# A change to a kernel

A Trainium2 kernel in raw Bass. Each change is traced through the code before it is run; then its result is given, and at the end why.

## The inputs

From the reference program:

~~~python
kernel_name = 'mk_prb_d1_jaxref_r8_94a32c'
~~~

The reference program's inputs, by name, type and shape:

~~~text
L0_attn_x: float32 [4, 1024, 128]
L0_attn_Wq: float32 [128, 128]
L0_attn_Wk: float32 [128, 64]
L0_attn_Wv: float32 [128, 64]
L0_attn_memory: float32 [64, 64]
L0_attn_memory_norm: float32 [64]
L0_attn_memory_weight: float32 [1]
L0_ffn_gw1: float32 [32, 128]
L0_ffn_gb1: float32 [32]
L0_ffn_gw2: float32 [8, 32]
L0_ffn_gb2: float32 [8]
L0_ffn_qWm: float32 [128, 128]
L0_ffn_qU: float32 [8, 128, 16]
L0_ffn_qS: float32 [8, 16]
L0_ffn_qV: float32 [8, 16, 128]
L0_ffn_qb: float32 [128]
L0_ffn_kWm: float32 [128, 128]
L0_ffn_kU: float32 [8, 128, 16]
L0_ffn_kS: float32 [8, 16]
L0_ffn_kV: float32 [8, 16, 128]
L0_ffn_kb: float32 [128]
L0_ffn_vWm: float32 [128, 128]
L0_ffn_vU: float32 [8, 128, 16]
L0_ffn_vS: float32 [8, 16]
L0_ffn_vV: float32 [8, 16, 128]
L0_ffn_vb: float32 [128]
L0_ffn_oWm: float32 [128, 128]
L0_ffn_oU: float32 [8, 128, 16]
L0_ffn_oS: float32 [8, 16]
L0_ffn_oV: float32 [8, 16, 128]
L0_ffn_ob: float32 [128]
~~~

## The kernel

This version passes the check below. Parts that the changes do not touch are left out, as marked.

~~~python
import concourse.bass as bass
from concourse import mybir
from contextlib import ExitStack
FP32 = mybir.dt.float32
BF16 = mybir.dt.bfloat16
ALU = mybir.AluOpType
ACT = mybir.ActivationFunctionType
AX = mybir.AxisListType
def attention_mix_kernel(nc, x, w_attn, w_main, u_t, v_er, s_er, b_qkv, b_o, g_w1, g_b1, g_w2, g_b2,
                         mem_aug, mem_w, ident_in, before_in, out):
    B, S, D = x.shape
    E = g_w2.shape[1]
    GH = g_w1.shape[1]
    HD = 8
    NH = D // HD
    T = S // 128
    J = 4
    HG = NH // J
    RG = 2 * HG
    RU = 2 * RG
    NG = B * RG
    NU = 2 * NG
    HQ = S // 2
    ST = HQ // 128
    GC = J * HD
    MW = D // 2 + 1
    SCALE = float(HD) ** -0.5
    EPS = 1e-5
    PARTS = 3
    KR = 6 * HD
    Q_RUNS = [(0, 3, 0), (3, 2, 0), (5, 1, 0)]
    K_RUNS = [(0, 3, 0), (3, 2, 1), (5, 1, 2)]
    LOADS = 2 * (len(Q_RUNS) + len(K_RUNS))
    SHIFTS = 8
    JOB = 16 * PARTS
    q_parts = nc.dram_tensor("q_parts", (NG, J, PARTS, HD, S), BF16, kind="Internal").ap()
    k_parts = nc.dram_tensor("k_parts", (NG, J, PARTS, HD, S), BF16, kind="Internal").ap()
    ctx = ExitStack()
    with ctx:
        def sb(name, shape, dt=FP32):
            return ctx.enter_context(nc.sbuf_tensor(name, shape, dt))
        def sem(name):
            return ctx.enter_context(nc.semaphore(name))
# ... lines 44 to 58 left out
        before = sb("before", [1, E, E])
        bn_st = sb("bn_st", [128, B * T, 6])
        bn_mv = sb("bn_mv", [128, B * T, 2])
        rstd = sb("rstd", [128, 3, B * T])
# ... lines 63 to 67 left out
        gate_h = sb("gate_h", [GH, 2 * GH])
# ... lines 69 to 91 left out
        v_now = sb("v_now", [128, 2, T, J, 32])
        exp_q = sb("exp_q", [128, 2, 2, S], BF16)
        exp_k = sb("exp_k", [128, 2, J, S], BF16)
        max_q = sb("max_q", [128, 2, J, S], BF16)
        max_k = sb("max_k", [128, 2, 2, S], BF16)
# ... lines 97 to 99 left out
        p_exp = sb("p_exp", [128, 2, J, HQ])
# ... lines 101 to 106 left out
        psum = ctx.enter_context(nc.psum_tensor("psum", [128, 8 * 512], FP32))
        def bank(n, k=1):
            return psum[:, n * 512:(n + k) * 512]
        x_first = sem("x_first")
        x_rest = sem("x_rest")
        w_first = sem("w_first")
        w_loaded = sem("w_loaded")
        init_step = sem("init_step")
        init_done = sem("init_done")
        ln_step = sem("ln_step")
        ln_done = sem("ln_done")
        ones_step = sem("ones_step")
        w_scaled = sem("w_scaled")
        pow_in = sem("pow_in")
        pow_out = sem("pow_out")
        xn_ready = sem("xn_ready")
        to_act = sem("to_act")
        act_took = sem("act_took")
# ... lines 125 to 144 left out
        first_split = sem("first_split")
        split_step = sem("split_step")
        first_stored = sem("first_stored")
        q_stored = sem("q_stored")
        k_stored = sem("k_stored")
        x_step = sem("x_step")
        max_loaded = sem("max_loaded")
        exp_loaded = sem("exp_loaded")
        shift_loaded = sem("shift_loaded")
        v_staged = sem("v_staged")
        scores_ready = sem("scores_ready")
        exp_done = sem("exp_done")
        pv_done = sem("pv_done")
        pv_evac = sem("pv_evac")
        ring_full = sem("ring_full")
        ring_free = sem("ring_free")
        maxima_turned = sem("maxima_turned")
        maxima_taken = sem("maxima_taken")
# ... lines 163 to 175 left out
        ACT_TAKES = 14
        GATE_STEPS = 12
        TAKE = {"x": 1, "q": 3, "k": 5, "v": 7}
        def take(name, part):
            return TAKE[name] + part % 2 + 6 * (part // 2)
        LEAD = T + T // 2 + 1
        FIRST, LAST = -LEAD, NU * T
        PERIOD = 4 * T
        ROW = RU * T
        LOOP_FROM = T
        ROUNDS = (LAST - LEAD - LOOP_FROM) // PERIOD
        LOOP_TO = LOOP_FROM + ROUNDS * PERIOD
        END = LAST + T // 2
        RR = ROW // PERIOD
        WORK = 2 * PERIOD
        def has_max(s):
            return 0 <= s + LEAD < LAST
        def has_scores(s):
            return 0 <= s < LAST
        def has_pv(s):
            return 0 <= s - 1 < LAST
        def has_shift(s):
            return s % T == 2 * T - LEAD and 0 <= s // T + 1 < NU
        def has_out(s):
            return s % T == 2 and 0 <= s // T - 1 < NU
        entry, entries_before, n = {}, {}, 0
        for s in range(FIRST, END):
            entries_before[s] = n
            for kind in ("max", "max2"):
                if has_max(s):
                    entry[kind, s] = n
                    n += 1
        n_entries = n
        PER_ROUND = entries_before[LOOP_FROM + PERIOD] - entries_before[LOOP_FROM]
        def pv_bank(unit):
            return bank(6 + unit % 2)
        def slot(e):
            return bank(2 + 2 * (e % 2), 2)
        def fixed(base, step):
            return base
        TENSOR = {5: ("x", 0), 6: ("x", 1), 7: ("hidden", 0), 12: ("logits", 0), 13: ("q", 0), 14: ("q", 1),
                  15: ("k", 0), 20: ("gates", 0), 21: ("k", 1), 22: ("v", 0), 23: ("v", 1), 29: ("memory", 0),
                  30: ("memory", 1), 31: ("memory", 2), 37: ("memory", 3), 38: ("weights", 0), 39: ("q", 2),
                  45: ("q", 3), 46: ("k", 2), 47: ("k", 3), 53: ("v", 2), 54: ("v", 3), 55: ("turn", 0),
                  61: ("turn", 1), 62: ("out", 0), 63: ("out", 1)}
        TENSOR_0 = {-13: ("hidden", 0), -12: ("logits", 0), -10: ("memory", 0), -9: ("memory", 1),
                    -8: ("memory", 2), -7: ("memory", 3), -5: ("gates", 0), -3: ("weights", 0), -2: ("q", 2),
                    -1: ("q", 3), 4: ("k", 2), 5: ("k", 3), 6: ("v", 2), 7: ("v", 3)}
        VECTOR = {0: [[("norm", 0)], []], 1: [[("norm", 1)], []], 4: [[("norm", 2)], [("norm", 3)]],
                  7: [[("hidden", 0)], []], 12: [[("gate", 1)], [("gate", 2)]], 13: [[("gate", 3)], [("gate", 4)]],
                  14: [[("gate", 5)], [("gate", 6)]], 15: [[("gate", 7)], [("gate", 8)]],
                  16: [[("gate", 9)], [("gate", 10)]], 17: [[("gate", 11)], [("gate", 12)]],
                  18: [[], [("gate", 13)]], 20: [[("gates", 0)], []], 21: [[("elu", 0)], []],
                  22: [[("elu", 1)], []], 23: [[("ug", 0), ("ug", 1)], [("ug", 2), ("ug", 3)]],
                  29: [[("memory", 0)], []], 30: [[("memory", 1)], []], 31: [[("memory", 2)], []],
                  37: [[("memory", 3)], []], 38: [[("weights", 0)], []], 48: [[("share", 0)], []],
                  49: [[("share", 1)], []], 51: [[("share", 2)], []], 52: [[("share", 3)], []],
                  62: [[("out", 0)], []], 63: [[("out", 1)], []]}
        VECTOR_0 = {-13: [[("hidden", 0)], []], -12: [[("gate", 1), ("elu", 0)], [("gate", 2)]],
                    -11: [[("gate", 3), ("elu", 1)], [("gate", 4)]], -10: [[("memory", 0), ("gate", 5)], [("gate", 6)]],
                    -9: [[("memory", 1), ("gate", 7)], [("gate", 8)]],
                    -8: [[("memory", 2), ("gate", 9)], [("gate", 10)]],
                    -7: [[("memory", 3), ("gate", 11)], [("gate", 12)]], -6: [[("gate", 13)], []],
                    -5: [[("gates", 0)], []], -4: [[("ug", 0), ("ug", 1), ("ug", 2), ("ug", 3)], []],
                    -3: [[("weights", 0)], []]}
        SCALAR = {13: [("gate exp", 0)], 16: [("neg", 0)], 18: [("tanh", 0)], 19: [("exp", 0)], 40: [("gather", 0)],
                  41: [("gather", 1)], 43: [("gather", 2)], 44: [("gather", 3)]}
        SCALAR_0 = {-11: [("gate exp", 0)]}
        OF_OUTPUT = ("turn", "out", "share", "gather")
        def first_row(b):
            return isinstance(b, int) and b == 0
        def wanted(work, b, o):
            return (o if work[0] in OF_OUTPUT else b) is not None
        def tensor_work(m, b, o):
            work = (TENSOR_0 if first_row(b) else TENSOR).get(m)
            return work if work and wanted(work, b, o) else None
        def stream(eng, substep, last):
            def rounds(count, index):
                with eng.Fori(0, count) as i:
                    for s in range(LOOP_FROM, LOOP_FROM + PERIOD):
                        substep(s, lambda base, step: index(i) * step + base, None, None, None)
            def work(b, o, at):
                for m in range(WORK):
                    substep(LOOP_FROM + m, at, m, b, o)
            for s in range(FIRST, LOOP_FROM):
                substep(s, fixed, s, 0, None)
            work(1, None, fixed)
            rounds(RR - 2, lambda i: i + 2)
            with eng.Fori(1, B - 1) as b:
                work(b + 1, b - 1, lambda base, step: b * (RR * step) + base)
                rounds(RR - 2, lambda i: b * RR + i + 2)
            done = (B - 1) * RR
            work(None, B - 2, lambda base, step: base + done * step)
            rounds(ROUNDS - done - 2, lambda i: i + (done + 2))
            for s in range(LOOP_TO, END):
                substep(s, fixed, None, None, None)
            last()
        def load_operand(eng, dst, slot_no, parts, group, runs, done):
            for h in range(2):
                rows = parts[group].rearrange("(p h) c d s -> h (c d) p s", h=2)[h]
                for block, count, part in runs:
                    at = 64 * h + HD * block
                    cols = slice(h, J, 2) if dst.shape[2] == J else slice(0, 2)
                    eng.dma_start(dst[at:at + HD * count, slot_no, cols, :],
                                  rows[HD * part:HD * (part + count)]).then_inc(done, 16)
        def store_parts(eng, k, b, done):
            for c, part in enumerate((part_hi[:, k, :], part_mid[:, k % 2, :], part_lo[:, k % 2, :])):
                dst, at = ((q_parts, c), (k_parts, PARTS - 1 - c))[k % 2]
                first = b * RG + (k // 2) * HG
                groups = slice(first, first + HG) if isinstance(b, int) else bass.ds(first, HG)
                eng.dma_start(dst[groups, :, at, :, :].rearrange("g j d s -> (g j) d s"), part).then_inc(done, 16)
        WEIGHTS = [(w_m[:, :, :], w_main), (u_sb[:, :, :], u_t), (v_sb[:, :, :], v_er), (s_sb[:, :], s_er),
# ... lines 288 to 292 left out
        def _(sp):
            for b in range(B):
                sp.dma_start(x_all[:, b * T:(b + 1) * T, :],
                             x[b].rearrange("(t p) d -> p t d", p=128)).then_inc(x_rest if b else x_first, 16)
            for k in range(2):
                sp.wait_ge(first_split, k + 1)
                store_parts(sp, k, 0, first_stored)
            sp.wait_ge(first_stored, 2 * JOB)
            sp.wait_ge(init_done, 7)
            for g in range(2):
                load_operand(sp, max_q, g, q_parts, g, Q_RUNS, max_loaded)
                load_operand(sp, max_k, g, k_parts, g, K_RUNS, max_loaded)
                if g == 0:
                    load_operand(sp, exp_q, 0, q_parts, 0, Q_RUNS, exp_loaded)
                    load_operand(sp, exp_k, 0, k_parts, 0, K_RUNS, exp_loaded)
            def place_shift(unit, g, at):
                sp.wait_ge(maxima_taken, at(unit + 1, 8))
                half = unit % 2
                for c, src in enumerate((shift_hi, shift_lo)):
                    for h in range(2):
                        row = 64 * h + KR + c
                        for p in range(2):
                            first = (2 * h + p) * ST
                            sp.dma_start(exp_q[row:row + 1, g % 2, p, half * HQ:(half + 1) * HQ],
                                         src[first:first + ST, half, :]).then_inc(shift_loaded, 16)
            place_shift(0, 0, fixed)
            def group(g, at):
                if g + 1 < NG:
                    sp.wait_ge(scores_ready, at(8 * T * g + 1, 32 * T))
                    load_operand(sp, exp_q, (g + 1) % 2, q_parts, at(g + 1, 4), Q_RUNS, exp_loaded)
                    load_operand(sp, exp_k, (g + 1) % 2, k_parts, at(g + 1, 4), K_RUNS, exp_loaded)
                place_shift(2 * g + 1, g, at)
                if g + 2 < NG:
                    sp.wait_ge(ring_full, at(entry["max", 2 * T * (g + 1) - LEAD] + 1, 2 * PER_ROUND))
                    if (g + 2) % HG == 0:
                        sp.wait_ge(q_stored, at(JOB * ((g + 2) // HG), JOB))
                        sp.wait_ge(k_stored, at(JOB * ((g + 2) // HG), JOB))
                    load_operand(sp, max_q, g % 2, q_parts, at(g + 2, 4), Q_RUNS, max_loaded)
                    load_operand(sp, max_k, g % 2, k_parts, at(g + 2, 4), K_RUNS, max_loaded)
                if g + 1 < NG:
                    place_shift(2 * g + 2, g + 1, at)
            group(0, fixed)
            turns = (NG - 3) // HG
            with sp.Fori(0, turns) as i:
                for g in range(1, 1 + HG):
                    group(g, lambda base, step: i * step + base)
            for g in range(1 + turns * HG, NG):
                group(g, fixed)
            for h in range(2):
                sp.wait_ge(out_summed, 2 * (B - 1) + h + 1)
                sp.dma_start(out[B - 1, h * HQ:(h + 1) * HQ].rearrange("(t p) d -> p t d", p=128),
                             mixed[:, h * ST:(h + 1) * ST, :]).then_inc(last_stored, 16)
            sp.wait_ge(last_stored, 32)
            sp.wait_ge(out_stored, 16 * (B - 1))
        @block.gpsimd
        def _(pool):
            pool.memset(half_power[:, :], -0.5).then_inc(init_step, 1)
            pool.wait_ge(init_step, 1)
            for part in (slice(0, T), slice(T, B * T)):
                pool.wait_ge(pow_in, 2 if part.start else 1)
                pool.tensor_tensor(rstd[:, 0, part], rstd[:, 1, part], half_power[:, part],
                                   ALU.pow).then_inc(pow_out, 1)
                if part.start:
                    break
                pool.memset(gate_h[:, :], 0.0).then_inc(init_done, 1)
                pool.memset(max_q[:, :, :, :].bitcast(FP32), 0.0).then_inc(init_done, 1)
                pool.memset(max_k[:, :, :, :].bitcast(FP32), 0.0).then_inc(init_done, 1)
                pool.memset(exp_q[:, :, :, :].bitcast(FP32), 0.0).then_inc(init_done, 1)
                pool.memset(v_now[:, :, :, :, :], 0.0).then_inc(init_step, 1)
                pool.wait_ge(init_step, 2)
                pool.memset(v_now[:, :, :, :, HD:HD + 1], 1.0).then_inc(init_done, 1)
            def split(k, b):
                q_or_k = (q_stored, k_stored)[k % 2]
                pool.wait_ge(hi_ready, b * 4 + (k + 1))
                pool.tensor_tensor(rest[:, :], full[:, k, :], part_hi[:, k, :], ALU.subtract)
                if isinstance(b, int) and b == 0:
                    pool.wait_ge(first_stored, 2 * JOB)
                else:
                    pool.wait_ge(q_or_k, b * (2 * JOB) + (k // 2 - 1) * JOB)
                pool.tensor_tensor(part_mid[:, k % 2, :], full[:, k, :], part_hi[:, k, :],
                                   ALU.subtract).then_inc(split_step, 1)
                n = 2 * k - 3
                pool.wait_ge(split_step, b * 8 + n)
                pool.tensor_tensor(part_lo[:, k % 2, :], rest[:, :], part_mid[:, k % 2, :],
                                   ALU.subtract).then_inc(split_step, 1)
                pool.wait_ge(split_step, b * 8 + (n + 1))
                pool.tensor_tensor(pass_on[:, 0:1], half_power[0:1, 0:1], half_power[0:1, 0:1], ALU.add)
                store_parts(pool, k, b, q_or_k)
            def add_memory(b):
                am = a_mem.rearrange("p t a c -> p t (a c)")
                pool.wait_ge(memory_taken, b * 4 + 4)
                pool.tensor_tensor(am, am, ob_row[:, :].unsqueeze(1).to_broadcast([128, T, D]),
                                   ALU.add).then_inc(x_step, 1)
                here = x_all[:, bass.ds(b * T, T), :]
                pool.wait_ge(x_step, b * 2 + 1)
                pool.wait_ge(w_loaded, 16 * len(WEIGHTS))
                pool.tensor_tensor(here, here, am, ALU.add).then_inc(x_step, 1)
            def mix(o):
                pool.wait_ge(mix_ready, o + 1)
                pool.wait_ge(x_step, o * 2 + 2)
                pool.wait_ge(w_loaded, 16 * len(WEIGHTS))
                pool.tensor_tensor(mixed[:, :, :], mixed[:, :, :], x_all[:, bass.ds(o * T, T), :],
                                   ALU.add).then_inc(x_mixed, 1)
            def store_out(o):
                pool.wait_ge(out_summed, o * 2 + 2)
                pool.tensor_tensor(pass_on[:, 1:2], half_power[0:1, 0:1], half_power[0:1, 0:1], ALU.add)
                pool.dma_start(out[o].rearrange("(t p) d -> p t d", p=128), mixed[:, :, :]).then_inc(out_stored, 16)
# ... lines 400 to 416 left out
        def _(act):
            act.dma_start(ident[:, :], ident_in).then_inc(w_first, 16)
            act.dma_start(w_a[:, :, :], w_attn).then_inc(w_first, 16)
            for dst, src in WEIGHTS:
                act.dma_start(dst, src).then_inc(w_loaded, 16)
            act.wait_ge(w_loaded, 16 * len(WEIGHTS))
            nc.scalar.activation(mw[:, 1:2], mw[:, 0:1], ACT.Exp, scale=-1.0).then_inc(gate_exp, 1)
            def empty(name, part, b, src):
                n = take(name, part)
                half = slice((part % 2) * HQ, (part % 2 + 1) * HQ)
                branch = part // 2
                if n == 3 and not first_row(b):
                    act.wait_ge(q_stored, b * (2 * JOB) - JOB)
                    act.wait_ge(k_stored, b * (2 * JOB) - JOB)
                    act.wait_ge(elu_ready, b)
                act.wait_ge(to_act, b * ACT_TAKES + n)
                if name == "x":
                    nc.scalar.activation(xnt[:, half], src, ACT.Identity,
                                         accum_out=pooled[:, part:part + 1]).then_inc(act_took, 1)
                elif name == "v":
                    tiles = slice((part % 2) * ST, (part % 2 + 1) * ST)
                    heads = v_all[:, bass.ds((b % 2) * RG + branch * HG, HG), tiles, :, :].rearrange(
                        "p g t j d -> p t g (j d)")
                    nc.scalar.activation(heads, src.rearrange("p (t g c) -> p t g c", t=ST, g=HG),
                                         ACT.Identity).then_inc(act_took, 1)
                else:
                    k = 2 * branch + (name == "k")
                    off = bias[:, k % 2:k % 2 + 1] if branch else 0.0
                    nc.scalar.activation(full[:, k, half], src, ACT.Identity, bias=off).then_inc(act_took, 1)
            def round_hi(name, part, b):
                k = 2 * (part // 2) + (name == "k")
                half = slice((part % 2) * HQ, (part % 2 + 1) * HQ)
                act.wait_ge(act_took, b * ACT_TAKES + take(name, part))
                done = nc.scalar.activation(part_hi[:, k, half], full[:, k, half], ACT.Identity)
                if part % 2:
                    done.then_inc(hi_ready, 1)
            def prepare(name, part, b, o):
                if name == "gate exp":
                    act.wait_ge(gate_step, b * GATE_STEPS + 2)
                    nc.scalar.activation(gate_e[:, :], logits[:, :], ACT.Exp,
                                         bias=gate_s[:, 0:1]).then_inc(gate_exp, 1)
                elif name == "neg":
                    act.wait_ge(act_took, b * ACT_TAKES + take("q", 1))
                    nc.scalar.activation(elu_a[:, :], full[:, 0, :], ACT.Relu, scale=-1.0).then_inc(neg_ready, 1)
                elif name == "tanh":
                    act.wait_ge(neg_ready, b + 1)
                    nc.scalar.activation(elu_t[:, :], elu_a[:, :], ACT.Tanh, scale=-0.5)
                elif name == "exp":
                    if not first_row(b):
                        act.wait_ge(x_step, b * 2)
                    nc.scalar.activation(elu_e[:, :], elu_a[:, :], ACT.Exp, scale=-1.0).then_inc(tanh_ready, 1)
                elif name == "gather":
                    gather(part, o)
# ... lines 470 to 475 left out
            def empty_turned(h, o, src):
                act.wait_ge(ct_ready, o * 2 + (h + 1))
                nc.scalar.activation(ctx_t[:, h * HQ:(h + 1) * HQ], src, ACT.Identity,
                                     bias=bias[:, 2:3]).then_inc(ct_evac, 1)
            def stage_v(g, at):
                nc.scalar.activation(v_now[:, g % 2, :, :, 0:HD], v_all[:, at(g, 2) % (2 * RG), :, :, :],
                                     ACT.Identity).then_inc(v_staged, 1)
            def last():
                o = B - 1
                act.wait_ge(elu_ready, B)
                for hg in range(HG):
                    act.wait_ge(heads_taken, o * RU + RU // 2 + 2 * hg + 2)
                    gather(hg, o)
                for h in range(2):
                    empty_turned(h, o, bank(2 + h))
            def substep(s, at, m, b, o):
                unit = s // T - 1
                work = tensor_work(m, b, o)
                for j in range(J):
                    if has_scores(s):
                        if j == 0 and s >= 2:
                            act.wait_ge(pv_done, at(s - 1, PERIOD))
                        n = J * s + j
                        act.wait_ge(scores_ready, at(n + 1, J * PERIOD))
                        nc.scalar.activation(p_exp[:, s % 2, j, :], bank(n % 2), ACT.Exp,
                                             scale=SCALE).then_inc(exp_done, 1)
                    if j == 1:
                        if s % (2 * T) == 2 and 0 <= s < LAST - 2 * T:
                            stage_v(s // (2 * T) + 1, at)
                        if work and work[0] in TAKE:
                            empty(*work, b, pv_bank(s // T + 1))
# ... lines 507 to 514 left out
                if s % T == 0 and 0 <= unit < NU:
                    act.wait_ge(pv_done, at(s, PERIOD))
                    nc.scalar.activation(pv_sb[:, unit % 2, :], bank(6 + unit % 2),
                                         ACT.Identity).then_inc(pv_evac, 1)
            for n, name in enumerate(("x", "q", "k")):
                for h in range(2):
                    empty(name, h, 0, bank(2 + 2 * n + h))
                    if n:
                        round_hi(name, h, 0)
            for name in ("neg", "tanh", "exp"):
                prepare(name, 0, 0, None)
            for h in range(2):
                empty("v", h, 0, bank(h))
            act.wait_ge(act_took, 8)
            act.wait_ge(init_done, 7)
            stage_v(0, fixed)
            stream(act, substep, last)
        @block.tensor
        def _(pe):
            def taken(name, part, b, o):
                if name in TAKE:
                    pe.wait_ge(act_took, b * ACT_TAKES + take(name, part))
                elif name == "hidden":
                    pe.wait_ge(hidden_ready, b + 1)
                elif name == "logits":
# ... lines 540 to 548 left out
                elif name == "out":
                    pe.wait_ge(out_summed, o * 2 + (part + 1))
            def prepare(name, part, b, o, dst):
                h, branch = part % 2, part // 2
                if name == "x":
# ... lines 554 to 557 left out
                elif name in ("q", "k"):
# ... lines 559 to 561 left out
                    w = (w_now if branch else w_a)[:, int(name == "k"), :]
                    nc.tensor.matmul(dst, w, xnt[:, h * HQ:(h + 1) * HQ], start=True, stop=True).then_inc(to_act, 1)
                elif name == "v":
                    w = (w_now if branch else w_a)[:, 2, :]
# ... lines 566 to 607 left out
                elif name == "out":
                    pe.wait_ge(ct_evac, o * 2 + (h + 1))
                    for t in range(ST):
                        rows = slice((h * ST + t) * 128, (h * ST + t + 1) * 128)
                        last = nc.tensor.matmul(dst[:, t * 128:(t + 1) * 128], ctx_t[:, rows], wo_all[:, o, :],
                                                start=True, stop=True)
                    last.then_inc(moe_ready, 1)
            def last():
                pe.wait_ge(ring_free, n_entries)
                for name in ("turn", "out"):
                    for h in range(2):
                        prepare(name, h, None, B - 1, bank((2 if name == "turn" else 4) + h))
            def claim(e, at):
                if e >= 2:
                    pe.wait_ge(ring_free, at(e - 1, PER_ROUND))
            def substep(s, at, m, b, o):
                unit, kt = s // T, s % T
                def before(*places):
                    for place in places:
# ... lines 627 to 646 left out
                def turn_maxima():
                    last_max = entry["max2", (unit + 2) * T - 1 - LEAD]
                    if unit >= 1:
                        pe.wait_ge(heads_taken, at(unit, 4))
                    pe.wait_ge(ring_free, at(last_max + 1, PER_ROUND))
                    nc.tensor.matmul(pv_bank(unit + 1)[0:16, 0:128], neg_max[:, (unit + 1) % 2, :], ident[:, :],
                                     start=True, stop=True).then_inc(maxima_turned, 1)
                def scores(j):
                    n = J * s + j
                    if n >= 2:
                        pe.wait_ge(exp_done, at(n - 1, J * PERIOD))
                    g, half = unit // 2, unit % 2
                    if kt == 0 and j == 0:
                        if half == 0:
                            pe.wait_ge(exp_loaded, at(16 * LOADS * (g + 1), 32 * LOADS))
                        pe.wait_ge(shift_loaded, at(16 * SHIFTS * (unit + 1), 64 * SHIFTS))
                    nc.tensor.matmul(bank(n % 2), exp_k[:, g % 2, j, kt * 128:(kt + 1) * 128],
                                     exp_q[:, g % 2, j // 2, half * HQ:(half + 1) * HQ],
                                     start=True, stop=True).then_inc(scores_ready, 1)
                def pv():
                    q = s - 1
                    u, t = q // T, q % T
                    pe.wait_ge(exp_done, at(J * s, J * PERIOD))
                    if t == 0 and before(*range(m - 2, m - 2 - T // 2, -1) if m is not None else ()):
                        taken(*before(*range(m - 2, m - 2 - T // 2, -1)), b, o)
                    if t == 0 and u % 2 == 0:
                        pe.wait_ge(v_staged, at(u // 2 + 1, 2))
                    for j in range(J):
                        last = nc.tensor.matmul(bank(6 + u % 2)[32 * j:32 * j + 32, :],
                                                v_now[:, (u // 2) % 2, t, j, :], p_exp[:, q % 2, j, :],
                                                start=(t == 0), stop=(t == T - 1))
                    last.then_inc(pv_done, 1)
                def maxima(h, kind):
                    e = entry[kind, s]
                    mu, mt = (s + LEAD) // T, (s + LEAD) % T
                    mg, half, p, t = mu // 2, mu % 2, mt // ST, mt % ST
                    claim(e, at)
                    if half == 0 and mt == 0 and kind == "max":
                        pe.wait_ge(max_loaded, at(16 * LOADS * max(mg + 1, 2), 32 * LOADS))
                    q0 = half * HQ + t * 128
                    for c in range(2):
                        mm = nc.tensor.matmul(slot(e)[:, c * HQ:(c + 1) * HQ],
                                              max_q[:, mg % 2, 2 * p + h, q0:q0 + 128],
                                              max_k[:, mg % 2, p, c * HQ:(c + 1) * HQ], start=True, stop=True)
                    mm.then_inc(ring_full, 1)
                if has_scores(s):
# ... lines 693 to 712 left out
            for n, name in enumerate(("x", "q", "k", "v")):
                for h in range(2):
                    prepare(name, h, 0, None, bank((2 + 2 * n + h) % 8))
            pe.wait_ge(act_took, 8)
            stream(pe, substep, last)
        @block.vector
        def _(dve):
            def statistics(part, k):
                for t in range(part.start, part.stop):
                    last = nc.vector.bn_stats(bn_st[:, t, :], x_all[:, t, :])
                last.then_inc(ln_step, 1)
                dve.wait_ge(ln_step, 5 * k + 1)
                for t in range(part.start, part.stop):
                    last = nc.vector.bn_aggr(bn_mv[:, t, :], bn_st[:, t, :])
                last.then_inc(ln_step, 1)
                dve.wait_ge(ln_step, 5 * k + 2)
                first, var, tmp = (rstd[:, i, part] for i in range(3))
                nc.vector.tensor_scalar(var, bn_mv[:, part, 1], EPS, None, ALU.add).then_inc(pow_in, 1)
                dve.wait_ge(pow_out, k + 1)
                nc.vector.tensor_tensor(tmp, first, first, ALU.mult).then_inc(ln_step, 1)
                dve.wait_ge(ln_step, 5 * k + 3)
                nc.vector.tensor_tensor(tmp, tmp, var, ALU.mult).then_inc(ln_step, 1)
                dve.wait_ge(ln_step, 5 * k + 4)
                nc.vector.tensor_scalar(tmp, tmp, -0.5, 1.5, ALU.mult, ALU.add).then_inc(ln_step, 1)
                dve.wait_ge(ln_step, 5 * k + 5)
                nc.vector.tensor_tensor(first, first, tmp, ALU.mult).then_inc(ln_done, 1)
                dve.wait_ge(ln_done, k + 1)
            def normalise(j, b):
                for t in (2 * j, 2 * j + 1):
                    last = nc.vector.tensor_scalar(xn[:, t, :], x_all[:, b * T + t, :], bn_mv[:, b * T + t, 0:1],
                                                   rstd[:, 0, bass.ds(b * T + t, 1)], ALU.subtract, ALU.mult)
                if j % 2:
                    last.then_inc(xn_ready, 1)
            dve.wait_ge(x_first, 16)
            statistics(slice(0, T), 0)
            for j in range(T // 2):
                normalise(j, 0)
            nc.vector.memset(exp_k[:, :, :, :].bitcast(FP32), 0.0).then_inc(ones_step, 1)
            dve.wait_ge(ones_step, 1)
            for h in range(2):
                nc.vector.memset(exp_k[64 * h + 32:64 * h + 64, :, h:J:2, :], 1.0).then_inc(init_done, 1)
            first_rest = mixed[:, :, :].rearrange("p t d -> p (t d)")
            for k in range(2):
                dve.wait_ge(hi_ready, k + 1)
                if k:
                    dve.wait_ge(first_split, 1)
                nc.vector.tensor_tensor(first_rest, full[:, k, :], part_hi[:, k, :],
                                        ALU.subtract).then_inc(first_step, 1)
                dve.wait_ge(first_step, 2 * k + 1)
                nc.vector.tensor_copy(part_mid[:, k, :], first_rest).then_inc(first_step, 1)
                dve.wait_ge(first_step, 2 * k + 2)
                nc.vector.tensor_tensor(part_lo[:, k, :], first_rest, part_mid[:, k, :],
                                        ALU.subtract).then_inc(first_split, 1)
            dve.wait_ge(x_rest, 16 * (B - 1))
            statistics(slice(T, B * T), 1)
            dve.wait_ge(w_loaded, 16 * len(WEIGHTS))
            nc.vector.tensor_scalar(gw1[:, :], gw1[:, :], 1.0 / S, None, ALU.mult).then_inc(w_scaled, 1)
            dve.wait_ge(gate_exp, 1)
            nc.vector.tensor_scalar(mw[:, 1:2], mw[:, 1:2], 1.0, None, ALU.add).then_inc(w_scaled, 1)
            dve.wait_ge(w_scaled, 2)
            nc.vector.reciprocal(mw[:, 2:3], mw[:, 1:2]).then_inc(w_scaled, 1)
            dve.wait_ge(w_scaled, 3)
            nc.vector.tensor_scalar(mw[:, 3:4], mw[:, 2:3], -1.0, 1.0, ALU.mult, ALU.add).then_inc(w_scaled, 1)
            dve.wait_ge(w_scaled, 4)
            weighted = mem_sb[:, :].rearrange("p (a c) -> p a c", a=2)[:, :, 0:MW - 1]
            nc.vector.tensor_scalar(weighted, weighted, mw[:, 2:3], None, ALU.mult).then_inc(w_scaled, 1)
            def gate(i, b):
                if i == 1:
                    dve.wait_ge(logits_full, b + 1)
# ... lines 782 to 815 left out
            def gate_bank(b):
                return (-12 if first_row(b) else LOOP_FROM + 12) // T + 1
            def prepare(name, part, b, o, src):
                if name == "norm":
                    normalise(part, b)
                elif name == "hidden":
                    if first_row(b):
                        dve.wait_ge(init_done, 7)
                    dve.wait_ge(hidden_full, b + 1)
                    nc.vector.tensor_scalar(gate_h[:, 0:1], src[0:GH, 0:1], gb1[:, 0:1], 0.0, ALU.add,
                                            ALU.max).then_inc(hidden_ready, 1)
                elif name == "gate":
                    gate(part, b)
                elif name == "gates":
                    dve.wait_ge(gates_full, b + 1)
                    nc.vector.tensor_scalar(gs[:, :], s_sb[:, :], src[:, 192:193], None,
                                            ALU.mult).then_inc(scale_taken, 1)
                elif name == "ug":
                    if part == 0:
                        dve.wait_ge(scale_taken, b + 1)
                    last = nc.vector.tensor_scalar(ug[:, part, :], u_sb[:, part, :], gs[:, part:part + 1], None,
                                                   ALU.mult)
                    if part == 3:
                        last.then_inc(ug_ready, 1)
                elif name == "elu" and part == 0:
                    dve.wait_ge(tanh_ready, b + 1)
                    nc.vector.scalar_tensor_tensor(elu_t[:, :], elu_e[:, :], 1.0, elu_t[:, :], ALU.add,
                                                   ALU.mult).then_inc(elu_step, 1)
                elif name == "elu":
                    dve.wait_ge(elu_step, b + 1)
                    nc.vector.scalar_tensor_tensor(elu_a[:, :], full[:, 0, :], 0.0, elu_t[:, :], ALU.max,
                                                   ALU.add).then_inc(elu_ready, 1)
                elif name == "memory":
                    num = src.rearrange("p (t n) -> p t n", t=2)[:, :, 0:2 * MW].rearrange(
                        "p t (a c) -> p t a c", a=2)
                    dve.wait_ge(memory_full, b * 4 + (part + 1))
                    nc.vector.reciprocal(mem_inv[:, part, :, :], num[:, :, :, MW - 1]).then_inc(memory_inv, 1)
                    dve.wait_ge(memory_inv, b * 4 + (part + 1))
                    nc.vector.tensor_tensor(a_mem[:, part * 2:(part + 1) * 2, :, :], num[:, :, :, 0:MW - 1],
                                            mem_inv[:, part, :, :].unsqueeze(3).to_broadcast([128, 2, 2, MW - 1]),
                                            ALU.mult).then_inc(memory_taken, 1)
                elif name == "weights":
                    dve.wait_ge(weights_full, b + 1)
                    nc.vector.tensor_tensor(wo_all[:, b, :], src[:, 3 * D:4 * D], w_m[:, 3, :], ALU.add)
                    nc.vector.tensor_tensor(w_now[:, :, :], src[:, 0:3 * D].rearrange("p (w o) -> p w o", w=3),
                                            w_m[:, 0:3, :], ALU.add).then_inc(weights_ready, 1)
                elif name == "share":
                    if part == 0 and not first_row(o):
                        dve.wait_ge(out_stored, o * 16)
                    last = nc.vector.tensor_scalar(
                        mixed[:, :, part * GC:(part + 1) * GC].rearrange("p (h t) c -> p h t c", h=2),
                        ctx_all[:, bass.ds((o % 2) * RU + 2 * part, 2), :, :], mw[:, 3:4], None, ALU.mult)
                    if part == HG - 1:
                        last.then_inc(mix_ready, 1)
                elif name == "out":
                    dve.wait_ge(x_mixed, o + 1)
                    dve.wait_ge(moe_ready, o * 2 + (part + 1))
                    rows = mixed[:, part * ST:(part + 1) * ST, :]
                    nc.vector.tensor_tensor(rows, src.rearrange("p (t d) -> p t d", t=ST), rows,
                                            ALU.add).then_inc(out_summed, 1)
            def last():
                for h in range(2):
                    prepare("out", h, None, B - 1, bank(4 + h))
            def substep(s, at, m, b, o):
# ... lines 880 to 889 left out
                def maximum(h, kind):
                    e = entry[kind, s]
                    mu, mt = (s + LEAD) // T, (s + LEAD) % T
                    col = 8 * h + mt
                    dve.wait_ge(ring_full, at(e + 1, PER_ROUND))
                    nc.vector.tensor_reduce(neg_max[:, mu % 2, col:col + 1], slot(e), AX.X, ALU.max,
                                            negate=True).then_inc(ring_free, 1)
                if has_out(s):
                    heads = pv_bank(unit - 1).rearrange("p (t j c) -> p t j c", t=ST, j=J)
                    dve.wait_ge(heads_turned, at(unit, 4))
                    nc.vector.reciprocal(sum_inv[:, (unit - 1) % 2, :, :], heads[:, :, :, HD]).then_inc(inv_done, 1)
                if has_max(s):
                    maximum(0, "max")
# ... lines 903 to 915 left out
                    nc.vector.tensor_copy(shift_hi[:, (unit + 1) % 2, :], turned).then_inc(hi_done, 1)
                    dve.wait_ge(hi_done, at(unit + 2, 4))
                    nc.vector.tensor_tensor(shift_lo[:, (unit + 1) % 2, :], turned, shift_hi[:, (unit + 1) % 2, :],
                                            ALU.subtract).then_inc(maxima_taken, 1)
                if has_max(s):
                    maximum(1, "max2")
            stream(dve, substep, last)
def kernel(**inputs):
    import numpy as np
    import concourse.bacc as bacc
    from concourse.bass_utils import run_bass_kernel_spmd as run
    a = {k.replace("L0_", ""): np.ascontiguousarray(v) for k, v in inputs.items()}
    ws = ("q", "k", "v", "o")
    E, D, R = a["ffn_qU"].shape
    kv = a["attn_Wk"].shape[1]
    hd = 8
    def twice(w):
        return np.repeat(w.reshape(D, kv // hd, hd), 2, axis=1).reshape(D, D)
    mem = np.zeros((D, 2 * (kv + 1)), np.float32)
    for i in range(2):
        mem[i * kv:(i + 1) * kv, i * (kv + 1):i * (kv + 1) + kv] = a["attn_memory"]
        mem[i * kv:(i + 1) * kv, i * (kv + 1) + kv] = a["attn_memory_norm"]
    arrays = {
        "x": a["attn_x"],
        "w_attn": np.stack([a["attn_Wq"], twice(a["attn_Wk"]), twice(a["attn_Wv"])], axis=1),
        "w_main": np.stack([a[f"ffn_{w}Wm"].T for w in ws], axis=1),
        "u_t": np.stack([a[f"ffn_{w}U"].transpose(0, 2, 1).reshape(E * R, D) for w in ws], axis=1),
        "v_er": np.stack([a[f"ffn_{w}V"].reshape(E * R, D) for w in ws], axis=1),
        "s_er": np.stack([a[f"ffn_{w}S"].reshape(E * R) for w in ws], axis=1),
        "b_qkv": np.stack([a[f"ffn_{w}b"] for w in ("q", "k", "v")], axis=1),
        "b_o": a["ffn_ob"],
        "g_w1": a["ffn_gw1"].T,
        "g_b1": a["ffn_gb1"].reshape(-1, 1),
        "g_w2": a["ffn_gw2"].T,
        "g_b2": a["ffn_gb2"].reshape(1, E),
        "mem_aug": mem,
        "mem_w": a["attn_memory_weight"],
        "ident_in": np.eye(128, dtype=np.float32),
        "before_in": np.tri(E, k=-1, dtype=np.float32).reshape(1, E, E),
    }
    nc = bacc.Bacc("TRN2", target_bir_lowering=False, num_devices=1)
    maps, args = {}, []
    for name, v in arrays.items():
        v = np.ascontiguousarray(v)
        maps[f"in_{name}"] = v
        args.append(nc.dram_tensor(f"in_{name}", v.shape, mybir.dt.from_np(v.dtype), kind="ExternalInput").ap())
    out = nc.dram_tensor("out_0", a["attn_x"].shape, mybir.dt.float32, kind="ExternalOutput").ap()
    attention_mix_kernel(nc, *args, out)
    r = run(nc, [maps], core_ids=[0])
    return r.results[0]["out_0"]
~~~

## The check

Each version is built for the chip and then run in the instruction-level simulator with its race detector on. The run must end, and the outputs must be finite and agree with the reference within bounds. A version can fail by a data race, a semaphore race, a deadlock, NaN or inf, wrong values, a read of memory that it has not written, or a refusal by the build. The simulator fills memory that was never written with NaN and refuses most reads of bytes that still belong to an earlier tile.

## Change 1, to the kernel above

~~~diff
--- before.py
+++ after.py
@@ -27,6 +27,7 @@
     SCALE = float(HD) ** -0.5
     EPS = 1e-5
     PARTS = 3
+    TWO_ONES = 1.0 + 0x3F80 / 2 ** 23
     KR = 6 * HD
     Q_RUNS = [(0, 3, 0), (3, 2, 0), (5, 1, 0)]
     K_RUNS = [(0, 3, 0), (3, 2, 1), (5, 1, 2)]
@@ -113,9 +114,9 @@
         w_loaded = sem("w_loaded")
         init_step = sem("init_step")
         init_done = sem("init_done")
+        exp_init = sem("exp_init")
         ln_step = sem("ln_step")
         ln_done = sem("ln_done")
-        ones_step = sem("ones_step")
         w_scaled = sem("w_scaled")
         pow_in = sem("pow_in")
         pow_out = sem("pow_out")
@@ -148,7 +149,7 @@
         q_stored = sem("q_stored")
         k_stored = sem("k_stored")
         x_step = sem("x_step")
-        max_loaded = sem("max_loaded")
+        max_loaded = [sem("max_loaded_even"), sem("max_loaded_odd")]
         exp_loaded = sem("exp_loaded")
         shift_loaded = sem("shift_loaded")
         v_staged = sem("v_staged")
@@ -211,6 +212,12 @@
             return bank(6 + unit % 2)
         def slot(e):
             return bank(2 + 2 * (e % 2), 2)
+        FREE = (LAST - LEAD + 1) * J
+        score_bank, emptied_by, last_use = {}, {}, {}
+        for n in range(LAST * J):
+            score_bank[n] = n % 2 if n < FREE else (n - FREE) % 6
+            emptied_by[n] = last_use.get(score_bank[n], -1) + 1
+            last_use[score_bank[n]] = n
         def fixed(base, step):
             return base
         TENSOR = {5: ("x", 0), 6: ("x", 1), 7: ("hidden", 0), 12: ("logits", 0), 13: ("q", 0), 14: ("q", 1),
@@ -231,8 +238,8 @@
                   37: [[("memory", 3)], []], 38: [[("weights", 0)], []], 48: [[("share", 0)], []],
                   49: [[("share", 1)], []], 51: [[("share", 2)], []], 52: [[("share", 3)], []],
                   62: [[("out", 0)], []], 63: [[("out", 1)], []]}
-        VECTOR_0 = {-13: [[("hidden", 0)], []], -12: [[("gate", 1), ("elu", 0)], [("gate", 2)]],
-                    -11: [[("gate", 3), ("elu", 1)], [("gate", 4)]], -10: [[("memory", 0), ("gate", 5)], [("gate", 6)]],
+        VECTOR_0 = {-13: [[("hidden", 0)], []], -12: [[("gate", 1)], [("gate", 2)]],
+                    -11: [[("gate", 3)], [("gate", 4)]], -10: [[("memory", 0), ("gate", 5)], [("gate", 6)]],
                     -9: [[("memory", 1), ("gate", 7)], [("gate", 8)]],
                     -8: [[("memory", 2), ("gate", 9)], [("gate", 10)]],
                     -7: [[("memory", 3), ("gate", 11)], [("gate", 12)]], -6: [[("gate", 13)], []],
@@ -298,11 +305,12 @@
                 sp.wait_ge(first_split, k + 1)
                 store_parts(sp, k, 0, first_stored)
             sp.wait_ge(first_stored, 2 * JOB)
-            sp.wait_ge(init_done, 7)
+            sp.wait_ge(init_done, 3)
             for g in range(2):
-                load_operand(sp, max_q, g, q_parts, g, Q_RUNS, max_loaded)
-                load_operand(sp, max_k, g, k_parts, g, K_RUNS, max_loaded)
+                load_operand(sp, max_q, g, q_parts, g, Q_RUNS, max_loaded[g])
+                load_operand(sp, max_k, g, k_parts, g, K_RUNS, max_loaded[g])
                 if g == 0:
+                    sp.wait_ge(exp_init, 3)
                     load_operand(sp, exp_q, 0, q_parts, 0, Q_RUNS, exp_loaded)
                     load_operand(sp, exp_k, 0, k_parts, 0, K_RUNS, exp_loaded)
             def place_shift(unit, g, at):
@@ -327,8 +335,8 @@
                     if (g + 2) % HG == 0:
                         sp.wait_ge(q_stored, at(JOB * ((g + 2) // HG), JOB))
                         sp.wait_ge(k_stored, at(JOB * ((g + 2) // HG), JOB))
-                    load_operand(sp, max_q, g % 2, q_parts, at(g + 2, 4), Q_RUNS, max_loaded)
-                    load_operand(sp, max_k, g % 2, k_parts, at(g + 2, 4), K_RUNS, max_loaded)
+                    load_operand(sp, max_q, g % 2, q_parts, at(g + 2, 4), Q_RUNS, max_loaded[g % 2])
+                    load_operand(sp, max_k, g % 2, k_parts, at(g + 2, 4), K_RUNS, max_loaded[g % 2])
                 if g + 1 < NG:
                     place_shift(2 * g + 2, g + 1, at)
             group(0, fixed)
@@ -348,19 +356,25 @@
         def _(pool):
             pool.memset(half_power[:, :], -0.5).then_inc(init_step, 1)
             pool.wait_ge(init_step, 1)
-            for part in (slice(0, T), slice(T, B * T)):
-                pool.wait_ge(pow_in, 2 if part.start else 1)
+            def first_root(part, k):
+                pool.wait_ge(pow_in, k + 1)
                 pool.tensor_tensor(rstd[:, 0, part], rstd[:, 1, part], half_power[:, part],
                                    ALU.pow).then_inc(pow_out, 1)
-                if part.start:
-                    break
-                pool.memset(gate_h[:, :], 0.0).then_inc(init_done, 1)
-                pool.memset(max_q[:, :, :, :].bitcast(FP32), 0.0).then_inc(init_done, 1)
-                pool.memset(max_k[:, :, :, :].bitcast(FP32), 0.0).then_inc(init_done, 1)
-                pool.memset(exp_q[:, :, :, :].bitcast(FP32), 0.0).then_inc(init_done, 1)
-                pool.memset(v_now[:, :, :, :, :], 0.0).then_inc(init_step, 1)
-                pool.wait_ge(init_step, 2)
-                pool.memset(v_now[:, :, :, :, HD:HD + 1], 1.0).then_inc(init_done, 1)
+            first_root(slice(0, T), 0)
+            pool.memset(gate_h[:, :], 0.0).then_inc(init_done, 1)
+            pool.memset(max_q[:, :, :, :].bitcast(FP32), 0.0).then_inc(init_done, 1)
+            pool.memset(max_k[:, :, :, :].bitcast(FP32), 0.0).then_inc(init_done, 1)
+            pool.memset(v_now[:, :, :, :, :], 0.0).then_inc(init_step, 1)
+            pool.wait_ge(init_step, 2)
+            pool.memset(v_now[:, :, :, :, HD:HD + 1], 1.0).then_inc(init_done, 1)
+            pool.memset(exp_q[:, :, :, :].bitcast(FP32), 0.0).then_inc(exp_init, 1)
+            pool.memset(exp_k[:, :, :, :].bitcast(FP32), 0.0).then_inc(init_step, 1)
+            pool.wait_ge(init_step, 3)
+            for h in range(2):
+                pool.memset(exp_k[64 * h + 32:64 * h + 64, :, h:J:2, :].bitcast(FP32),
+                            TWO_ONES).then_inc(exp_init, 1)
+                pool.wait_ge(exp_init, 2 + h)
+            first_root(slice(T, B * T), 1)
             def split(k, b):
                 q_or_k = (q_stored, k_stored)[k % 2]
                 pool.wait_ge(hi_ready, b * 4 + (k + 1))
@@ -497,7 +511,7 @@
                             act.wait_ge(pv_done, at(s - 1, PERIOD))
                         n = J * s + j
                         act.wait_ge(scores_ready, at(n + 1, J * PERIOD))
-                        nc.scalar.activation(p_exp[:, s % 2, j, :], bank(n % 2), ACT.Exp,
+                        nc.scalar.activation(p_exp[:, s % 2, j, :], bank(score_bank[n]), ACT.Exp,
                                              scale=SCALE).then_inc(exp_done, 1)
                     if j == 1:
                         if s % (2 * T) == 2 and 0 <= s < LAST - 2 * T:
@@ -526,7 +540,7 @@
             for h in range(2):
                 empty("v", h, 0, bank(h))
             act.wait_ge(act_took, 8)
-            act.wait_ge(init_done, 7)
+            act.wait_ge(init_done, 4)
             stage_v(0, fixed)
             stream(act, substep, last)
         @block.tensor
@@ -613,7 +627,7 @@
                                                 start=True, stop=True)
                     last.then_inc(moe_ready, 1)
             def last():
-                pe.wait_ge(ring_free, n_entries)
+                pe.wait_ge(exp_done, LAST * J)
                 for name in ("turn", "out"):
                     for h in range(2):
                         prepare(name, h, None, B - 1, bank((2 if name == "turn" else 4) + h))
@@ -653,14 +667,16 @@
                                      start=True, stop=True).then_inc(maxima_turned, 1)
                 def scores(j):
                     n = J * s + j
-                    if n >= 2:
-                        pe.wait_ge(exp_done, at(n - 1, J * PERIOD))
+                    if emptied_by[n]:
+                        pe.wait_ge(exp_done, at(emptied_by[n], J * PERIOD))
+                    elif score_bank[n] >= 2:
+                        pe.wait_ge(ring_free, n_entries)
                     g, half = unit // 2, unit % 2
                     if kt == 0 and j == 0:
                         if half == 0:
                             pe.wait_ge(exp_loaded, at(16 * LOADS * (g + 1), 32 * LOADS))
                         pe.wait_ge(shift_loaded, at(16 * SHIFTS * (unit + 1), 64 * SHIFTS))
-                    nc.tensor.matmul(bank(n % 2), exp_k[:, g % 2, j, kt * 128:(kt + 1) * 128],
+                    nc.tensor.matmul(bank(score_bank[n]), exp_k[:, g % 2, j, kt * 128:(kt + 1) * 128],
                                      exp_q[:, g % 2, j // 2, half * HQ:(half + 1) * HQ],
                                      start=True, stop=True).then_inc(scores_ready, 1)
                 def pv():
@@ -682,7 +698,7 @@
                     mg, half, p, t = mu // 2, mu % 2, mt // ST, mt % ST
                     claim(e, at)
                     if half == 0 and mt == 0 and kind == "max":
-                        pe.wait_ge(max_loaded, at(16 * LOADS * max(mg + 1, 2), 32 * LOADS))
+                        pe.wait_ge(max_loaded[mg % 2], at(16 * LOADS * (mg // 2 + 1), 16 * LOADS))
                     q0 = half * HQ + t * 128
                     for c in range(2):
                         mm = nc.tensor.matmul(slot(e)[:, c * HQ:(c + 1) * HQ],
@@ -717,7 +733,7 @@
             stream(pe, substep, last)
         @block.vector
         def _(dve):
-            def statistics(part, k):
+            def variance(part, k):
                 for t in range(part.start, part.stop):
                     last = nc.vector.bn_stats(bn_st[:, t, :], x_all[:, t, :])
                 last.then_inc(ln_step, 1)
@@ -726,8 +742,9 @@
                     last = nc.vector.bn_aggr(bn_mv[:, t, :], bn_st[:, t, :])
                 last.then_inc(ln_step, 1)
                 dve.wait_ge(ln_step, 5 * k + 2)
+                nc.vector.tensor_scalar(rstd[:, 1, part], bn_mv[:, part, 1], EPS, None, ALU.add).then_inc(pow_in, 1)
+            def inverse_root(part, k):
                 first, var, tmp = (rstd[:, i, part] for i in range(3))
-                nc.vector.tensor_scalar(var, bn_mv[:, part, 1], EPS, None, ALU.add).then_inc(pow_in, 1)
                 dve.wait_ge(pow_out, k + 1)
                 nc.vector.tensor_tensor(tmp, first, first, ALU.mult).then_inc(ln_step, 1)
                 dve.wait_ge(ln_step, 5 * k + 3)
@@ -744,13 +761,10 @@
                 if j % 2:
                     last.then_inc(xn_ready, 1)
             dve.wait_ge(x_first, 16)
-            statistics(slice(0, T), 0)
+            variance(slice(0, T), 0)
+            inverse_root(slice(0, T), 0)
             for j in range(T // 2):
                 normalise(j, 0)
-            nc.vector.memset(exp_k[:, :, :, :].bitcast(FP32), 0.0).then_inc(ones_step, 1)
-            dve.wait_ge(ones_step, 1)
-            for h in range(2):
-                nc.vector.memset(exp_k[64 * h + 32:64 * h + 64, :, h:J:2, :], 1.0).then_inc(init_done, 1)
             first_rest = mixed[:, :, :].rearrange("p t d -> p (t d)")
             for k in range(2):
                 dve.wait_ge(hi_ready, k + 1)
@@ -764,7 +778,7 @@
                 nc.vector.tensor_tensor(part_lo[:, k, :], first_rest, part_mid[:, k, :],
                                         ALU.subtract).then_inc(first_split, 1)
             dve.wait_ge(x_rest, 16 * (B - 1))
-            statistics(slice(T, B * T), 1)
+            variance(slice(T, B * T), 1)
             dve.wait_ge(w_loaded, 16 * len(WEIGHTS))
             nc.vector.tensor_scalar(gw1[:, :], gw1[:, :], 1.0 / S, None, ALU.mult).then_inc(w_scaled, 1)
             dve.wait_ge(gate_exp, 1)
@@ -820,7 +834,7 @@
                     normalise(part, b)
                 elif name == "hidden":
                     if first_row(b):
-                        dve.wait_ge(init_done, 7)
+                        dve.wait_ge(init_done, 4)
                     dve.wait_ge(hidden_full, b + 1)
                     nc.vector.tensor_scalar(gate_h[:, 0:1], src[0:GH, 0:1], gb1[:, 0:1], 0.0, ALU.add,
                                             ALU.max).then_inc(hidden_ready, 1)
@@ -919,6 +933,9 @@
                                             ALU.subtract).then_inc(maxima_taken, 1)
                 if has_max(s):
                     maximum(1, "max2")
+            prepare("elu", 0, 0, None, None)
+            prepare("elu", 1, 0, None, None)
+            inverse_root(slice(T, B * T), 1)
             stream(dve, substep, last)
 def kernel(**inputs):
     import numpy as np
~~~

### Trace

1. Hunks in order.
- `TWO_ONES`: new fp32 constant.
- Semaphores: `exp_init` added, `ones_step` removed, `max_loaded` split into even and odd.
- `score_bank`, `emptied_by`: tail scores rotate over banks 0 to 5.
- `VECTOR_0`: both `elu` entries removed.
- SP: `init_done` 7 becomes 3; `exp_init` 3 before the exp loads; `max_loaded[g]`, `max_loaded[g % 2]`.
- Pool: `first_root`, memsets reordered, `exp_k` memsets moved here.
- ACT: reads `bank(score_bank[n])`; `init_done` 4.
- PE: `last()` waits on `exp_done`; `scores` waits and banks; parity wait in `maxima`.
- DVE: `statistics` split into `variance` and `inverse_root`; `exp_k` memsets removed; `init_done` 4; `elu` 0, `elu` 1 and `inverse_root(.., 1)` before `stream`.

2. Sizes. `[128, ...]` operands with `D` columns and the `out` matmul give D = 128, so NH = 16, HG = 4, RG = 8, RU = 16. `bank(n % 2)` is read into HQ columns, so HQ = 512, S = 1024, T = 8. Then LEAD = 13 (matching key -13 of `TENSOR_0`), PERIOD = 32, LAST = 128B, LOADS = 12. ROUNDS = (128B - 21) // 32 = 4B - 1 and LOOP_TO = 8 + 32(4B - 1) = 128B - 24.

3. `TWO_ONES`. 1.0 is 0x3F800000, and adding 0x3F80 / 2^23 sets the mantissa to 0x3F80, giving 0x3F803F80, two bf16 ones. The view has a contiguous last dim of S bf16, 512 words, with the stride on the head dim. It starts at partition 32 or 96 and spans 32 partitions, a whole quadrant, in SBUF, which Pool can write.

4. Increments of `init_done`. The passing code counts gate_h, max_q, max_k, exp_q, v_now ones and two DVE memsets, which is 7. The new code counts gate_h (1), max_q (2), max_k (3), v_now ones (4), all from Pool. `act.wait_ge(init_done, 4)` and `dve.wait_ge(init_done, 4)` need all four, so they are exact.

5. Can `sp.wait_ge(init_done, 3)` be met by another set of three, for example without `max_k`? The Trainium skill, "GPSIMD Engine Reference", states that completion needs all eight cores and that cores run ahead of each other across instructions, so completion order is not taken from issue order here. The fourth increment sits behind `pool.wait_ge(init_step, 2)`, which waits on the `v_now` zero memset. That memset is issued after `max_k`, and each core takes its share of `max_k` before its share of `v_now`. Its completion therefore lies after every core has passed the three earlier memsets. The first three increments are gate_h, max_q, max_k, which is what `load_operand(sp, max_q, ...)` needs. This is a partial count; whether the detector credits that argument is a residual risk.

6. `exp_init`. The increments are exp_q zero (1), ones h=0 (2) and ones h=1 (3). `pool.wait_ge(init_step, 3)` orders the `exp_k` zero memset before the ones, with `init_step` counting half_power, v_now, exp_k. `pool.wait_ge(exp_init, 2 + h)` needs 2 before the third increment is issued, then 3. `sp.wait_ge(exp_init, 3)` is the full count. The loads overwrite rows 32..47 of the ones with data, and rows 48, 49 stay 1.0 for the shift rows. `place_shift(0, ...)` and the slot 1 loads follow on SP after that wait. PE reads sit behind `exp_loaded`, hence behind the memsets. The removed `ones_step` wait is replaced by `init_step` 3.

7. `max_loaded` parity. Group g adds 16 × 12 = 192 to `max_loaded[g % 2]`. PE waits `192 * (mg // 2 + 1)`: mg=0 needs even 192, mg=1 odd 192, mg=2 even 384, the last group NG-1 odd 192 × NG/2. One PE round is 32 substeps, 4 units, 2 groups, so parity is static and the step is `16 * LOADS`. The SP loop steps 4 groups, so `g % 2` is static too. Can loads of group g+2 fill the count for group g? They follow `sp.wait_ge(ring_full, entry["max", 16(g+1) - 13] + 1)`, the first maxima of group g+1, issued on PE after the wait for group g. One batch is in flight per semaphore, as the Trainium skill, "DMA: Bandwidth & Descriptors", asks.

8. Score banks in the loop. FREE = (LAST - 12) × 4, first met at s = LAST - 12, above LOOP_TO = LAST - 24. All looped substeps keep `n % 2`. For 2 ≤ n < FREE, `emptied_by[n]` = n - 2 + 1 = n - 1, the old value. For n = 0, 1 it is 0 with bank below 2, so no wait.

9. Score banks in the tail, with n = FREE + k.
- k=0: bank 0, last use FREE-2, waits FREE-1. k=1: bank 1, waits FREE.
- k=2..5: banks 2..5, never used for scores, wait `ring_free >= n_entries`.
- k=6: bank 0, last use FREE, waits FREE+1.
- k=47: bank 5, last use k=41, waits FREE+42.

The last maxima run at s = LAST - 14, before s = LAST - 12 on PE, so `ring_free` can reach `n_entries` without later PE work. That count covers every `tensor_reduce(..., slot(e), ...)` on banks 2..5. ACT reads the same `score_bank[n]`. Banks 6 and 7 are untouched. `p_exp` reuse is still held by `act.wait_ge(pv_done, at(s - 1, PERIOD))`. PE runs further ahead only in its bank writes.

10. `last()` on PE. `turn` and `out` write banks 2..5, now read by the tail exps. `pe.wait_ge(exp_done, LAST * J)` is the full count of exps. The removed `ring_free` wait is still executed earlier on PE at k=2, so DVE's reads stay ordered. The body of `turn` is left out.

11. `elu` before the stream. `elu` 0 waits `tanh_ready` 1, given by ACT's prologue `exp`, which needs only `act_took` and `neg_ready`. ACT also needs `w_loaded` and PE's projections, which depend on `xn_ready`, issued earlier on DVE. `elu` 1 waits `elu_step` 1. Both ran at -12 and -11 before, and now run earlier with the same waits; of DVE those waits need only work issued earlier, so no cycle forms. The nested function `gate` and `prepare` are defined before these calls.

12. `inverse_root(.., 1)` deferred. `ln_step` counts: variance k=1 gives 6 and 7, inverse_root gives 8, 9, 10. No other printed increment falls between. `dve.wait_ge(pow_out, 2)` needs `first_root(slice(T, B * T), 1)`, which needs `pow_in` 2 from `variance`, already issued, and Pool's memsets, which wait on nothing outside Pool. `var` is written before `pow_in`, and `pow_out` 2 follows it. `dve.wait_ge(ln_done, 2)` precedes the stream's `normalise` for rows 1 onward. Pool's later work (lines 400 to 416) is left out; it followed the second `pow` in both versions.

13. Weighing. No certain fault was found in the printed lines. The riskiest new accesses are the tail score writes into banks 2..5, closed by `pe.wait_ge(ring_free, n_entries)` and by `pe.wait_ge(exp_done, LAST * J)`. The weakest closure is the partial `init_done` 3 wait of step 5, which could be reported as a semaphore race. The forecast is that the version passes.

Verdict before the run: it passes the check (chance of passing: 70 in 100).

### Result

The version passed the check.

## Why change 1 passed

A near version failed with a data race:

~~~text
RaceCondition: Serialization hazard (Pool instruction with Q7 core 0 writing SBUF partitions 32-47 then Pool instruction with Q7 core 2 writing SBUF partitions 32-47): the earlier instruction is Pool instruction #15 and engine Pool is only synchronized with Pool instructions through #14 when the current instruction issues; two Q7 cores both reading, or both writing, the same 16 SBUF partitions at the same time can corrupt data and hang the Pool engine (seen on trn2 hardware). Make the Pool engine wait for the earlier instruction's completion before it issues the current one.
Earlier instruction:
[cut]
~~~

From that version to this one:

~~~diff
--- before.py
+++ after.py
@@ -374,4 +374,5 @@
                 pool.memset(exp_k[64 * h + 32:64 * h + 64, :, h:J:2, :].bitcast(FP32),
                             TWO_ONES).then_inc(exp_init, 1)
+                pool.wait_ge(exp_init, 2 + h)
             first_root(slice(T, B * T), 1)
             def split(k, b):
~~~

The change moves the `exp_k` memsets from DVE to Pool, so the ones are now written by Q7 cores. For h = 1, `pool.memset(exp_k[64 * h + 32:64 * h + 64, ...], TWO_ONES)` is followed on Pool by the `pow` of `first_root(slice(T, B * T), 1)`, whose own wait `pool.wait_ge(pow_in, k + 1)` waits only on DVE.

The added `pool.wait_ge(exp_init, 2 + h)` makes Pool wait for each memset's completion: 2 after h = 0, 3 after h = 1.

The rule comes from the near version's message: two Q7 cores writing the same 16 partitions at once can corrupt data and hang Pool, whichever tensors they touch. It names core 0, then core 2, on partitions 32-47. The pair is likely the h = 0 memset (partitions 32-63) and that `pow`, whose `rstd` output spans 128 partitions. The h = 1 memset writes 96-127 only, outside the named range.

In the earlier kernel DVE issued these memsets, so no Q7 core wrote them. The chip itself was not run.

The trace in hindsight. Step 13 rested the forecast on steps 5, 9 and 10, and the counts of the trace hold on recount (`exp_init` 3, LOOP_TO = LAST - 24, FREE at LAST - 12).

Step 6 read `pool.wait_ge(exp_init, 2 + h)` only as ordering of semaphore increments. It never looked at the following `pow` on Pool, the hazard that line closes. Step 5's "each core takes its share" rests on each core taking Pool instructions in order, not on which partitions a core serves, so the message does not contradict it.

The pass settles, for the simulator only, the `init_done` 3 doubt. Step 2's sizes were inferred. Steps 10 and 12 noted left-out lines (`turn`, Pool's later work).

To carry over. When a write to a partition range that does not start at partition 0 is moved onto Pool, check that Pool waits for its completion, by a semaphore wait or an explicit drain, before the next Pool instruction in which another Q7 core writes those partitions, even in another tensor.
